# A change to a kernel

A Trainium2 kernel in raw Bass. Each change is traced through the code before it is run; then its result is given, and at the end why.

## The inputs

The reference program's inputs, by name, type and shape:

~~~text
x: float32 [6250, 256]
src: int32 [100000]
dst: int32 [100000]
L0_gnn_Wq: float32 [256, 256]
L0_gnn_bq: float32 [256]
L0_gnn_Wk: float32 [256, 256]
L0_gnn_bk: float32 [256]
L0_gnn_Wv: float32 [256, 256]
L0_gnn_bv: float32 [256]
L0_gnn_Wo: float32 [256, 256]
L0_gnn_bo: float32 [256]
L0_gnn_W1: float32 [256, 512]
L0_gnn_b1: float32 [512]
L0_gnn_W2: float32 [512, 256]
L0_gnn_b2: float32 [256]
L0_gnn_bn1_g: float32 [256]
L0_gnn_bn1_b: float32 [256]
L0_gnn_bn2_g: float32 [256]
L0_gnn_bn2_b: float32 [256]
L1_gnn_w1: float32 [256, 512]
L1_gnn_b1: float32 [512]
L1_gnn_eps1: float32 []
L1_gnn_w2: float32 [512, 512]
L1_gnn_b2: float32 [512]
L1_gnn_eps2: float32 []
L1_gnn_w3: float32 [512, 256]
L1_gnn_b3: float32 [256]
L1_gnn_eps3: float32 []
~~~

## The kernel

This version passes the check below. Parts that the changes do not touch are left out, as marked.

~~~python
import concourse.bass as bass
from concourse import mybir
from contextlib import ExitStack
import itertools
from collections import namedtuple
F32 = mybir.dt.float32
F32R = mybir.dt.float32r
BF16 = mybir.dt.bfloat16
I32 = mybir.dt.int32
ALU = mybir.AluOpType
ACT = mybir.ActivationFunctionType
AX = mybir.AxisListType
N = 6250
E = 100000
D = 256
HEADS = 8
DH = D // HEADS
DFF = 512
HID = 512
P = 128
NB = 125
BLOCKS = N // NB
PAIRS = BLOCKS // 2
NU = 2 * NB
UNITS = N // NU
UNIT_PAIRS = UNITS // 2
T = 17
RE = T * P
TW = D + HEADS
EPP = 800
EP = E // EPP
REC = 4
GATHERED = 16 * T
BIG = 1.0e30
# ... lines 35 to 37 left out
GD = 5
GB = NB // GD
CODES = BLOCKS * GD
CAP = 128
ROW = 16
ROWS = CAP // ROW
FAR = 1.0e6
OV = 32
CHUNK = NB
# ... lines 47 to 53 stand in the diff
PIECE = 4
HIGH = -4096
WAIT_REGISTERS = itertools.count()
def wait_apart(engine, sem, value, least):
    if not isinstance(value, int):
        held = engine.alloc_register(f"wait_value{next(WAIT_REGISTERS)}")
        engine.reg_mov(held, value)
# ... lines 61 to 65 left out
        self.engine, self.sem, self.n = engine, sem, 0
    def step(self, instruction):
        self.n += 1
        instruction.then_inc(self.sem, 1)
        self.engine.wait_ge(self.sem, self.n)
# ... lines 71 to 73 left out
        self.n = 0
def build(nc, x, src, dst, Wq, bq, Wk, bk, Wv, bv, Wo, bo, W1, b1, W2, b2, g1, be1, g2, be2,
          w1, c1, eps1, w2, c2, eps2, w3, c3, eps3, out):
    edges = nc.dram_tensor("edge_records", (E + RE, REC), I32).ap()
    table0 = nc.dram_tensor("table0", (N, TW), F32).ap()
    table1 = nc.dram_tensor("table1", (N, D), F32).ap()
    table2 = nc.dram_tensor("table2", (N, HID), F32).ap()
# ... lines 81 to 87 stand in the diff
    with ExitStack() as ctx:
        def sb(name, shape, dt=F32):
            return ctx.enter_context(nc.sbuf_tensor(name, shape, dt))
        banks = [ctx.enter_context(nc.psum_tensor(f"bank{n}", [P, 512], F32)) for n in range(8)]
        arena = sb("arena", [P, 2 * N])
        hT = arena[:, :].rearrange("p (k n) -> p k n", k=2)
        onehot = [sb(f"onehot{s}", [P, T, NB]) for s in range(2)]
        record = [sb(f"record{s}", [P, T, REC], I32) for s in range(2)]
        relative = [sb(f"relative{s}", [P, T]) for s in range(2)]
        identity = sb("identity", [P, P])
        identity_bf = sb("identity_bf", [P, P], BF16)
        column = sb("column", [P, NB])
        minus_base = sb("minus_base", [P, BLOCKS])
        zeros = sb("zeros", [P, 512], BF16)
        end_mask = sb("end_mask", [P, T])
        eps_ln = sb("eps_ln", [P, 1])
# ... lines 104 to 110 stand in the diff
        shift = sb("shift", [P, 2])
        spread = sb("spread", [P, 2])
        boT = sb("boT", [P, 2])
        b1T = sb("b1T", [P, 4])
        b2T = sb("b2T", [P, 2])
        bnT = sb("bnT", [P, 4, 2])
        c1T = sb("c1T", [P, 4])
        one_eps = sb("one_eps", [P, 3])
        early = ctx.enter_context(ExitStack())
        def early_sb(name, shape, dt=F32):
            return early.enter_context(nc.sbuf_tensor(name, shape, dt))
# ... lines 122 to 133 left out
            def sem(name):
                taken.append(nc.alloc_semaphore(name))
                return taken[-1]
            phase.callback(clear)
            return sem
        def first_store(engine, stored):
            n = next(spare_rows)
            engine.dma_start(spare[n:n + 1, :], identity[0:1, :]).then_inc(stored, 16)
        def block_rows(table, b):
            return table[bass.ds(b * NB, NB), :]
        def node_columns(k, b):
            return hT[:, k, bass.ds(b * NB, NB)]
        with ExitStack() as phase:
            sem = phase_semaphores(phase)
            loaded = sem("weights_loaded")
            dst_loaded = sem("dst_loaded")
            src_loaded = sem("src_loaded")
            edge_memset = sem("edge_memset")
            made = sem("constants_made")
            masks = sem("masks_made")
            records_made = sem("records_made")
# ... lines 155 to 208 stand in the diff
            def _(sp):
                sp.wait_ge(edge_memset, 1)
                sp.dma_start(dst_int[:, 1:EPP + 1], dst.rearrange("(p e) -> p e", e=EPP)).then_inc(dst_loaded, 16)
                dst_rows = dst.rearrange("(p e) -> p e", e=EPP)
                with nc.allow_non_contiguous_dma("one neighbour per partition"):
                    sp.dma_start(dst_int[1:EP, 0:1], dst_rows[0:EP - 1, EPP - 1:EPP]).then_inc(dst_loaded, 16)
                    sp.dma_start(dst_int[0:EP - 1, EPP + 1:EPP + 2], dst_rows[1:EP, 0:1]).then_inc(dst_loaded, 16)
                sp.dma_start(src_int, src.rearrange("(p e) -> p e", e=EPP)).then_inc(src_loaded, 16)
                for n, w in enumerate((Wq, Wk, Wv)):
                    sp.dma_start(wqkv_sb[:, :, n * D:(n + 1) * D], w.rearrange("(k p) n -> p k n", p=P)).then_inc(loaded, 16)
                for n, b in enumerate((bq, bk, bv)):
                    sp.dma_start(bqkv_sb[:, n * D:(n + 1) * D], b.partition_broadcast(NB)).then_inc(loaded, 16)
# ... lines 221 to 243 stand in the diff
            @block.scalar
            def _(act):
                with nc.allow_non_contiguous_dma("vectors of one value per channel"):
                    loads = [(boT[:, :], bo), (b1T[:, :], b1), (b2T[:, :], b2), (c1T[:, :], c1),
                             (bnT[:, 0, :], g1), (bnT[:, 1, :], be1), (bnT[:, 2, :], g2), (bnT[:, 3, :], be2)]
                    for tile, v in loads:
                        act.dma_start(tile, v.rearrange("(k p) -> p k", p=P)).then_inc(made, 16)
                    for n, e in enumerate((eps1, eps2, eps3)):
                        act.dma_start(eps_f[:, n:n + 1], e.partition_broadcast(P)).then_inc(made, 16)
                act.wait_ge(made, 16 * (len(loads) + 3))
            @block.gpsimd
            def _(pool):
                order = InOrder(pool, pool_order)
                order.step(pool.memset(identity[:, :], 0.0))
                pool.affine_select(out=identity[:, :], in_=identity[:, :], compare_op=ALU.not_equal, fill=1.0,
                                   base=0, pattern=[[-1, P]], channel_multiplier=1).then_inc(masks, 1)
                order.step(pool.memset(end_mask[:, :], 0.0))
                pool.affine_select(out=end_mask[:, :], in_=end_mask[:, :], compare_op=ALU.not_equal, fill=1.0,
                                   base=-(T - 1) - (P - 1), pattern=[[1, T]], channel_multiplier=1)
                pool.iota(column[:, :], pattern=[[1, NB]], base=0, channel_multiplier=0,
                          allow_small_or_imprecise_dtypes=True).then_inc(masks, 1)
                pool.iota(minus_base[:, :], pattern=[[-NB, BLOCKS]], base=0, channel_multiplier=0,
                          allow_small_or_imprecise_dtypes=True).then_inc(masks, 1)
# ... lines 267 to 280 stand in the diff
                dve.memset(dst_int, -1).then_inc(edge_memset, 1)
                order.step(dve.memset(tail, 0.0))
                order.step(dve.memset(tail[:, :, 1], BIG))
                order.step(dve.memset(pair_tail, -FAR))
# ... lines 285 to 312 stand in the diff
                order.step(dve.scalar_tensor_tensor(pair_all[:, :, 0], high_f[:, :], -float(NB), src_f[:, :], ALU.mult, ALU.add))
# ... lines 314 to 367 stand in the diff
            made = sem("d_made")
            lists_ready, lists_turned, lists_copied = sem("d_lists_ready"), sem("d_lists_turned"), sem("d_lists_copied")
            pair_ready, pair_summed, summed_read = sem("d_pair_ready"), sem("d_pair_summed"), sem("d_summed_read")
            stage_stored = [sem(f"d_stage_stored{k}") for k in range(2)]
            dve_order = sem("d_dve_order")
            def tile(name, shape, dt=F32):
                return phase.enter_context(nc.sbuf_tensor(f"d_{name}", shape, dt))
            HOT = 8
            fetched = tile("fetched", [P, CHUNKS_G, CAP, 2])
            flat = tile("flat", [CHUNK, 2, CAP])
            lists = tile("lists", [P, CHUNKS_G, 2, CHUNK])
            low_iota, code_iota = tile("low_iota", [P, P], BF16), tile("code_iota", [P, CODES], BF16)
            low_hot = [tile(f"low_hot{k}", [P, P], BF16) for k in range(HOT)]
            code_hot = [tile(f"code_hot{k}", [P, CODES], BF16) for k in range(HOT)]
            stage = [tile(f"stage{k}", [P, BLOCKS, NB], BF16) for k in range(2)]
            HALVES = [(g, min(g + 2, GB)) for g in range(0, GB, 2)]
            NH = len(HALVES)
            block = phase.enter_context(nc.Block())
            @block.gpsimd
            def _(pool):
                pool.iota(low_iota[:, :], pattern=[[1, P]], base=0, channel_multiplier=0,
                          allow_small_or_imprecise_dtypes=True).then_inc(made, 1)
                pool.iota(code_iota[:, :], pattern=[[1, CODES]], base=0, channel_multiplier=0,
                          allow_small_or_imprecise_dtypes=True).then_inc(made, 1)
                for c in range(CHUNKS_G):
                    for r in range(ROWS):
                        pool.indirect_dma_start(
                            out=fetched[:, c, r * ROW:(r + 1) * ROW, :].rearrange("p e k -> p (e k)"), out_offset=None, in_=pairs,
                            in_offset=bass.IndirectOffsetOnAxis(ap=group_rows[:, c, r:r + 1], axis=0),
                        ).then_inc(rows_fetched[c], 16)
            @block.sync
            def _(sp):
                for d in range(DENSE):
                    sp.wait_ge(summed_read, (d + 1) * NH)
                    sp.dma_start(adjacency[d, :, :], stage[d % 2][:, :, :].rearrange("p h n -> p (h n)")).then_inc(stage_stored[d % 2], 16)
                sp.wait_ge(stage_stored[0], 16 * (DENSE - DENSE // 2))
                sp.wait_ge(stage_stored[1], 16 * (DENSE // 2))
            @block.vector
            def _(dve):
                order = InOrder(dve, dve_order)
                dve.wait_ge(made, 2)
                for c in range(CHUNKS_G):
                    dve.wait_ge(rows_fetched[c], 16 * ROWS)
# ... lines 411 to 417 stand in the diff
                        if g >= HOT:
                            dve.wait_ge(pair_summed, g + 1 - HOT)
                        dve.tensor_scalar(low_hot[g % HOT][:, :], low_iota[:, :], lists[:, c, 0, k:k + 1], None, ALU.is_equal)
                        dve.tensor_scalar(code_hot[g % HOT][:, :], code_iota[:, :], lists[:, c, 1, k:k + 1], None,
                                          ALU.is_equal).then_inc(pair_ready, 1)
            @block.scalar
            def _(act):
                def copy_lists(c):
                    act.wait_ge(lists_turned, c + 1)
                    act.activation(lists[:, c, :, :].rearrange("p k g -> p (k g)"), banks[7][:, 0:2 * CHUNK], ACT.Copy).then_inc(lists_copied, 1)
                copy_lists(0)
                for d in range(DENSE):
                    if d >= 2:
                        act.wait_ge(stage_stored[d % 2], 16 * (d // 2))
                    for h, (g0, g1) in enumerate(HALVES):
                        act.wait_ge(pair_summed, d * GB + g1)
                        act.activation(stage[d % 2][:, :, GD * g0:GD * g1].rearrange("p h (g n) -> p g h n", n=GD),
                                       banks[(d * NH + h) % 7][:, 0:(g1 - g0) * CODES].rearrange("p (g h n) -> p g h n", h=BLOCKS, n=GD),
                                       ACT.Copy).then_inc(summed_read, 1)
                    if d % PER_CHUNK == PER_CHUNK - 1 and d < DENSE - 1:
                        copy_lists(d // PER_CHUNK + 1)
            @block.tensor
            def _(pe):
                for c in range(CHUNKS_G):
                    pe.wait_ge(lists_ready, c + 1)
                    if c:
                        pe.wait_ge(lists_copied, c)
                    for k in range(2):
                        last = pe.transpose(banks[7][:, k * CHUNK:(k + 1) * CHUNK], flat[:, k, :], identity[0:CHUNK, 0:CHUNK])
                    last.then_inc(lists_turned, 1)
                    for d in range(c * PER_CHUNK, (c + 1) * PER_CHUNK):
                        for h, (g0, g1) in enumerate(HALVES):
# ... lines 450 to 452 left out
                            for g in range(g0, g1):
                                at = d * GB + g
                                pe.wait_ge(pair_ready, at + 1)
                                pe.matmul(banks[n % 7][:, (g - g0) * CODES:(g - g0 + 1) * CODES], low_hot[at % HOT][:, :],
                                          code_hot[at % HOT][:, :], start=True, stop=True).then_inc(pair_summed, 1)
        with ExitStack() as phase:
# ... lines 459 to 461 left out
            def tiles(name, shape):
                return [phase.enter_context(nc.sbuf_tensor(f"{name}{s}", shape, F32)) for s in range(2)]
# ... lines 464 to 470 left out
            six, two = tiles("six", [NB, 6]), tiles("two", [NB, 2])
# ... lines 472 to 530 left out
            def _(act):
                with act.Fori(0, PAIRS) as i:
                    for s in range(2):
                        act.wait_ge(var_ready, i * 2 + s + 1)
                        act.activation(std[s][:, :], two[s][:, 1:2], ACT.Sqrt, bias=eps_ln[0:NB, :]).then_inc(std_ready, 1)
# ... lines 536 to 555 left out
        with ExitStack() as phase:
# ... lines 557 to 559 left out
            def tiles(name, shape, dt=F32):
                return [phase.enter_context(nc.sbuf_tensor(f"a_{name}{s}", shape, dt)) for s in range(2)]
# ... lines 562 to 621 left out
            def in_order_of_use(engine, one_round):
                def first(s, b):
# ... lines 624 to 640 left out
            def _(sp):
                rounds = counters(sp, "sp_rounds")
                def load_records(s, at):
                    sp.wait_ge(ends_ready[s], count_of(sp, rounds[s]) + 1)
                    sp.dma_start(record[s][:, :, :].rearrange("p j c -> p (j c)"),
                                 edges[bass.ds(at, RE), :].rearrange("(p j) c -> p (j c)", j=T)).then_inc(record_loaded[s], 16)
# ... lines 647 to 649 left out
            def _(pool):
                rounds = counters(pool, "pool_rounds")
                def gather(s, at):
                    before = count_of(pool, rounds[s])
                    wait_apart(pool, record_loaded[s], before * 16 + 16, 16)
                    for q, (j0, j1) in enumerate(QUARTERS):
                        wait_apart(pool, quarters_used[s], before * NQ + q + 1, 1)
                        for j in range(j0, j1):
                            pool.indirect_dma_start(
                                out=gathered0[s][:, j * TW:(j + 1) * TW], out_offset=None, in_=table0,
                                in_offset=bass.IndirectOffsetOnAxis(ap=record[s][:, j, 0:1], axis=0),
# ... lines 661 to 664 left out
            def _(dve):
# ... lines 666 to 686 left out
                flat = "p h j -> p (h j)"
# ... lines 688 to 700 left out
                def prepare_onehot(s):
                    dve.tensor_tensor(onehot_bf[s][:, :, :], column[:, :].unsqueeze(1).broadcast_to([P, T, NB]),
                                      relative[s][:, :].unsqueeze(2).broadcast_to([P, T, NB]), ALU.is_equal).then_inc(onehot_ready[s], 1)
# ... lines 704 to 714 left out
                def scan_partitions(s, r):
                    dve.wait_ge(tops_turned[s], r)
                    dve.wait_ge(bias_copied[s], r)
                    dve.tensor_tensor_scan(scanned[s][:, 1:P + 1], biasT[s][:, :], mix_ps[s][0:HEADS, 0:P],
                                           -BIG, ALU.add, ALU.max).then_inc(scan_ready[s], 1)
                def segment_maxima(s, r):
# ... lines 721 to 732 left out
                    dve.tensor_tensor(parts[:, 2, :, 0:HEADS], ends[s][:, :, :], parts[:, 1, :, 0:HEADS],
                                      ALU.subtract).then_inc(ends_ready[s], 1)
                def node_maxima(s, b, r):
                    own = scores[:, bass.ds(b, 1), :].rearrange("p o h -> p (o h)")
# ... lines 737 to 747 left out
                    dve.tensor_tensor(parts[:, 2, HEADS:2 * HEADS], tmp8[s][:, :], parts[:, 1, HEADS:2 * HEADS],
                                      ALU.subtract).then_inc(node_ready[s], 1)
# ... lines 750 to 757 left out
                def weigh(s, r):
                    rows = gathered0[s].rearrange("p (j c) -> p j c", c=TW)
                    values = rows[:, :, 0:D].rearrange("p j (h c) -> p j h c", c=DH)
                    dve.wait_ge(weights_ready[s], r)
                    for j0, j1 in QUARTERS:
                        dve.tensor_tensor(values[:, j0:j1], values[:, j0:j1],
                                          rows[:, j0:j1, D:TW].unsqueeze(3).broadcast_to([P, j1 - j0, HEADS, DH]),
                                          ALU.mult).then_inc(weighted[s], 1)
                def self_shift(s, i):
                    own = self_alpha[:, bass.ds(2 * i + s, 1), :].rearrange("p o h -> p (o h)")
                    dve.tensor_tensor(selfw[s][:, :], own, node_m[s][:, :], ALU.subtract).then_inc(self_shifted[s], 1)
# ... lines 769 to 772 left out
                def attend(s):
# ... lines 774 to 784 left out
                    dve.tensor_tensor(by_head(self_row[s][:, :]), by_head(self_row[s][:, :]), heads(tmp8[s][:, :]),
                                      ALU.mult).then_inc(attended[s], 1)
# ... lines 787 to 852 left out
            def _(act):
                rounds = counters(act, "act_rounds")
                act.wait_ge(tables_ready, 1)
                def begin_block(s, i):
                    b = 2 * i + s
                    act.wait_ge(block_done[s], i + 1)
                    act.dma_start(self_row[s][:, :], table0[bass.ds(b * NB, NB), 0:D]).then_inc(self_loaded[s], 16)
# ... lines 860 to 919 left out
            def _(pe):
# ... lines 921 to 935 left out
                def prepare(s, chunks):
                    before = count_of(pe, rounds[s])
                    if chunks[0] == 0:
                        pe.wait_ge(bias_ready[s], before + 1)
                        pe.transpose(mix_ps[s][0:HEADS, P:2 * P], bias[s][:, :], identity[:, :]).then_inc(bias_turned[s], 1)
# ... lines 941 to 949 left out
                def turn_tops(s, r):
                    pe.wait_ge(scan1_ready[s], r)
                    pe.transpose(mix_ps[s][0:HEADS, 0:P], local[s][:, :, T - 1], identity[:, :]).then_inc(tops_turned[s], 1)
                def turn_carries(s, r):
                    wait_apart(pe, scan_ready[s], r, 1)
                    pe.transpose(node_ps[s][:, 288:288 + HEADS], scanned[s][:, 0:P], identity[0:HEADS, 0:HEADS]).then_inc(carry_ready[s], 1)
# ... lines 956 to 1031 left out
        with ExitStack() as phase:
# ... lines 1033 to 1045 left out
            def _(dve):
# ... lines 1047 to 1051 left out
                def normalise(s, u):
                    for m in range(2):
                        dve.tensor_scalar(unit_columns(m, u), unit_columns(m, u), gain[:, m:m + 1], shift[:, m:m + 1],
                                          ALU.mult, ALU.add).then_inc(normed[s], 1)
# ... lines 1056 to 1115 left out
        with ExitStack() as phase:
# ... lines 1117 to 1119 left out
            def tiles(name, shape):
                return [phase.enter_context(nc.sbuf_tensor(f"g_{name}{s}", shape, F32)) for s in range(2)]
# ... lines 1122 to 1129 left out
            six, two, std = tiles("six", [NB, 6]), tiles("two", [NB, 2]), tiles("std", [NB, 1])
# ... lines 1131 to 1185 left out
            def _(act):
# ... lines 1187 to 1190 left out
                def deviation(s, i):
                    act.wait_ge(var_ready[s], i + 1)
                    act.activation(std[s][:, :], two[s][:, 1:2], ACT.Sqrt, bias=eps_ln[0:NB, :]).then_inc(std_ready[s], 1)
# ... lines 1194 to 1230 left out
        def mixed_layer(n, table):
            last_layer = n == 2
            k_tiles = D // P
            with ExitStack() as phase:
# ... lines 1235 to 1237 left out
                def tiles(name, shape, dt=F32, count=2):
                    return [phase.enter_context(nc.sbuf_tensor(f"l{n}_{name}{s}", shape, dt)) for s in range(count)]
# ... lines 1240 to 1260 left out
                def piece(rows, at, n):
                    return arena[0:rows, 2 * T * D + at:2 * T * D + at + n]
# ... lines 1263 to 1270 left out
                own = tiles("own", [NB, D])
# ... lines 1272 to 1284 left out
                    def step(b, j=0):
                        for stage, lag in stages:
                            if 0 <= b - lag < BLOCKS:
                                stage(place(b - lag, j))
# ... lines 1289 to 1355 left out
                def _(pool):
                    rounds, few = counters(pool, "pool_r"), counters(pool, "pool_f")
                    def gather_few(k):
                        lo, hi = edge_range(pool, k)
                        with pool.Fori(lo, hi, OV) as at:
                            before = few_of(pool, few[k.t])
                            wait_apart(pool, few_loaded[k.t], before * 16 + 16, 16)
                            pool.indirect_dma_start(
                                out=few_rows[k.t][:, :], out_offset=None, in_=table,
                                in_offset=bass.IndirectOffsetOnAxis(ap=few_record[k.t][:, 0:1], axis=0),
                            ).then_inc(few_gathered[k.t], 16)
                            pool.reg_add(few[k.t], few[k.t], 1)
                    def gather(k):
# ... lines 1369 to 1372 left out
                        with pool.Fori(lo, hi, RE) as at:
                            before = count_of(pool, rounds[k.t])
                            wait_apart(pool, record_loaded[k.t], before * 16 + 16, 16)
                            for q, (j0, j1) in enumerate(QUARTERS):
                                wait_apart(pool, quarters_used[k.t], before * NQ + q + 1, 1)
                                for j in range(j0, j1):
                                    pool.indirect_dma_start(
                                        out=gathered[k.t][:, j, :], out_offset=None, in_=table,
                                        in_offset=bass.IndirectOffsetOnAxis(ap=record[k.t][:, j, 0:1], axis=0),
# ... lines 1382 to 1594 left out
        def wide_layer(n, table, w):
            k_tiles = w // P
            with ExitStack() as phase:
# ... lines 1598 to 1600 left out
                def tiles(name, shape):
                    return [phase.enter_context(nc.sbuf_tensor(f"l{n}_{name}{s}", shape, F32)) for s in range(2)]
# ... lines 1603 to 1611 left out
                own, z = tiles("own", [NB, w]), tiles("z", [NB, w])
# ... lines 1613 to 1621 left out
                    def step(b, j=0):
                        for stage, lag in stages:
                            if 0 <= b - lag < BLOCKS:
                                stage((b - lag) % 2, j + (b - lag) // 2)
# ... lines 1626 to 1796 left out
~~~

## The check

Each version is built for the chip and then run in the instruction-level simulator with its race detector on. The run must end, and the outputs must be finite and agree with the reference within bounds. A version can fail by a data race, a semaphore race, a deadlock, NaN or inf, wrong values, a read of memory that it has not written, or a refusal by the build. The simulator fills memory that was never written with NaN and refuses most reads of bytes that still belong to an earlier tile.

## Change 1, to the kernel above

~~~diff
--- before.py
+++ after.py
@@ -47,7 +47,7 @@
 CHUNKS_G = 5
 PER_CHUNK = CHUNK // GB
 DENSE = BLOCKS // 2
-HIST = 200
+CUTS = 2 * CHUNKS_G + 1
 PARTS = [(0, 9), (9, 18), (18, 26), (26, 34), (34, 42), (42, 50)]
 PART = 9
 RING = 3
@@ -81,7 +81,6 @@
     table3 = nc.dram_tensor("table3", (N, D), F32).ap()
     x1 = nc.dram_tensor("x1", (N, D), F32).ap()
     pairs = nc.dram_tensor("pair_records", (E // ROW + ROWS, 2 * ROW), F32).ap()
-    group_info = nc.dram_tensor("group_info", (BLOCKS, GB, 2), F32).ap()
     adjacency = nc.dram_tensor("adjacency", (DENSE, P, BLOCKS * NB), BF16).ap()
     spare = nc.dram_tensor("spare", (16, P), F32).ap()
     spare_rows = iter(range(16))
@@ -104,7 +103,7 @@
         eps_bn = sb("eps_bn", [P, 1])
         first_edge = sb("first_edge", [1, BLOCKS + 1], I32)
         dense_ends = sb("dense_ends", [1, 2, BLOCKS], I32)
-        group_sb = sb("group_sb", [CHUNK, CHUNKS_G, 2])
+        code_base = sb("code_base", [CHUNK, CHUNKS_G])
         group_rows = sb("group_rows", [P, CHUNKS_G, ROWS], I32)
         moments = sb("moments", [P, 2, 2])
         gain = sb("gain", [P, 2])
@@ -155,54 +154,54 @@
             records_stored = sem("records_stored")
             dve_order = sem("dve_order")
             pool_order = sem("pool_order")
-            hist_ready = sem("hist_ready")
-            hist_used = sem("hist_used")
-            hist_summed = sem("hist_summed")
-            totals_ready = sem("totals_ready")
-            starts_ready = sem("starts_ready")
-            ends_made = sem("ends_made")
-            ends_turned = sem("ends_turned")
+            lasts_ready = sem("lasts_ready")
+            lasts_spread = sem("lasts_spread")
+            rows_ready = sem("rows_ready")
+            rows_found = [sem(f"rows_found{c}") for c in range(CUTS)]
+            cuts_ready = sem("cuts_ready")
+            cuts_summed = sem("cuts_summed")
             pair_made = sem("pair_made")
             pair_stored = sem("pair_stored")
-            info_made = sem("info_made")
-            info_stored = sem("info_stored")
-            info_loaded = sem("info_loaded")
-            first, second = arena[:, :], phase.enter_context(nc.sbuf_tensor("scratch", [P, 11600], F32))[:, :]
-            def part_of(at, n):
-                return first[:, at:at + n] if at + n <= 2 * N else second[:, at - 2 * N:at - 2 * N + n]
             def piece(at, n):
-                return part_of(at, n)[0:EP, :]
-            AT = [0, 15000]
-            classes = [piece(AT[k], (BLOCKS + GB) * HIST // 2).bitcast(BF16).rearrange("p (c e) -> p c e", e=HIST)
-                       for k in range(2)]
-            dst_int = piece(7500, EPP + 2).bitcast(I32)
-            dst_f = piece(8302, EPP + 2)
-            record_all = piece(9104, EPP * REC).rearrange("p (e c) -> p e c", c=REC)
-            compared = piece(22500, EPP)
-            src_int = piece(23300, EPP).bitcast(I32)
-            pair_all = piece(12500 + 0, 2 * EPP).rearrange("p (e c) -> p e c", c=2)
-            whole = piece(14100, EPP).bitcast(I32)
-            tail = part_of(12304, T * REC).rearrange("p (e c) -> p e c", c=REC)
-            eps_f = part_of(12372, 3)
-            pair_tail = part_of(12376, 2 * ROW)[0:ROWS, :]
+                return arena[0:EP, at:at + n]
+            dst_int = piece(0, EPP + 2).bitcast(I32)
+            dst_f = piece(802, EPP + 2)
+            record_all = piece(1604, EPP * REC).rearrange("p (e c) -> p e c", c=REC)
+            compared = piece(4804, EPP)
+            src_int = piece(5604, EPP).bitcast(I32)
+            whole = piece(6404, EPP).bitcast(I32)
+            pair_all = piece(7204, 2 * EPP).rearrange("p (e c) -> p e c", c=2)
+            tail = arena[:, 8804:8804 + T * REC].rearrange("p (e c) -> p e c", c=REC)
+            eps_f = arena[:, 8872:8875]
+            pair_tail = arena[0:ROWS, 8876:8876 + 2 * ROW]
             def early_tile(name, shape, dt=F32):
                 return phase.enter_context(nc.sbuf_tensor(name, shape, dt))
+            found = early_tile("found", [EP, CUTS, EPP], I32)
             group_f = early_tile("group_f", [EP, EPP])
-            block_bf = early_tile("block_bf", [EP, EPP], BF16)
-            local_bf = early_tile("local_bf", [EP, EPP], BF16)
             src_f = early_tile("src_f", [EP, EPP])
             high_f = early_tile("high_f", [EP, EPP])
-            before_mask = early_tile("before_mask", [BLOCKS, BLOCKS + 1])
-            group_base = early_tile("group_base", [BLOCKS, GB])
-            ones_g = early_tile("ones_g", [BLOCKS, GB])
-            hist = early_tile("hist", [BLOCKS, GB])
-            upto = early_tile("upto", [BLOCKS, GB])
-            starts = early_tile("starts", [BLOCKS, 1])
-            first_row = early_tile("first_row", [BLOCKS, GB], I32)
-            info = early_tile("info", [BLOCKS, GB, 2])
-            over = early_tile("over", [BLOCKS, GB])
-            over_block = early_tile("over_block", [BLOCKS, 2])
-            ends_block = early_tile("ends_block", [BLOCKS, 2])
+            all_ones = early_tile("all_ones", [EP, EP])
+            lasts = early_tile("lasts", [EP, EP])
+            below = early_tile("below", [EP, EPP])
+            node = early_tile("node", [EP, 4])
+            which = early_tile("which", [EP, 1], I32)
+            member = early_tile("member", [EP, 1])
+            same = early_tile("same", [EP, EP])
+            member_row = early_tile("member_row", [EP, EP])
+            in_order = early_tile("in_order", [EP, CHUNKS_G])
+            node_steps = early_tile("node_steps", [EP, CHUNKS_G])
+            code_steps = early_tile("code_steps", [EP, CHUNKS_G])
+            cut_at = early_tile("cut_at", [EP, CUTS])
+            cut_row = early_tile("cut_row", [EP, CUTS])
+            cut_row_int = early_tile("cut_row_int", [EP, CUTS], I32)
+            cut_count = early_tile("cut_count", [EP, CUTS])
+            first_row = early_tile("first_row", [EP, CHUNKS_G], I32)
+            first_row_f = early_tile("first_row_f", [EP, CHUNKS_G])
+            over = early_tile("over", [EP, CHUNKS_G])
+            over_all = early_tile("over_all", [EP, CHUNKS_G])
+            first_f = early_tile("first_f", [1, BLOCKS + 1])
+            over_row = early_tile("over_row", [1, DENSE])
+            ends_f = early_tile("ends_f", [1, 2, DENSE])
             row_steps = early_tile("row_steps", [P, ROWS])
             block = phase.enter_context(nc.Block())
             @block.sync
@@ -221,23 +220,15 @@
                 for tile, w in ((wo_sb, Wo), (wf1_sb, W1), (wf2_sb, W2)):
                     sp.dma_start(tile[:, :, :], w.rearrange("(k p) n -> p k n", p=P)).then_inc(loaded, 16)
                 n_loads = 9
+                sp.wait_ge(pair_made, 1)
+                sp.dma_start(pairs[0:E // ROW, :].rearrange("(p r) c -> p (r c)", p=EP),
+                             pair_all.rearrange("p e c -> p (e c)")).then_inc(pair_stored, 16)
+                sp.dma_start(pairs[E // ROW:E // ROW + ROWS, :], pair_tail).then_inc(pair_stored, 16)
                 sp.wait_ge(records_made, 1)
                 sp.dma_start(edges[0:E, :].rearrange("(p e) c -> p (e c)", e=EPP),
                              record_all.bitcast(I32).rearrange("p e c -> p (e c)")).then_inc(records_stored, 16)
                 sp.dma_start(edges[E:E + RE, :].rearrange("(p e) c -> p (e c)", e=T),
                              tail.bitcast(I32).rearrange("p e c -> p (e c)")).then_inc(records_stored, 16)
-                sp.wait_ge(pair_made, 1)
-                sp.dma_start(pairs[0:E // ROW, :].rearrange("(p r) c -> p (r c)", p=EP),
-                             pair_all.rearrange("p e c -> p (e c)")).then_inc(pair_stored, 16)
-                sp.dma_start(pairs[E // ROW:E // ROW + ROWS, :], pair_tail).then_inc(pair_stored, 16)
-                sp.wait_ge(info_made, 1)
-                sp.dma_start(group_info[:, :, :].rearrange("b g k -> b (g k)"),
-                             info[:, :, :].rearrange("b g k -> b (g k)")).then_inc(info_stored, 16)
-                sp.wait_ge(info_stored, 16)
-                with nc.allow_non_contiguous_dma("two values per group"):
-                    for d in range(DENSE):
-                        c, q = d // PER_CHUNK, d % PER_CHUNK
-                        sp.dma_start(group_sb[q * GB:(q + 1) * GB, c, :], group_info[2 * d + 1, :, :]).then_inc(info_loaded, 16)
                 sp.wait_ge(loaded, 16 * n_loads)
                 sp.wait_ge(records_stored, 32)
                 sp.wait_ge(pair_stored, 32)
@@ -267,14 +258,25 @@
                 pool.memset(zeros[:, :], 0.0).then_inc(masks, 1)
                 pool.memset(eps_ln[:, :], LN_EPS).then_inc(masks, 1)
                 pool.memset(eps_bn[:, :], BN_EPS).then_inc(masks, 1)
-                pool.iota(group_base[:, :], pattern=[[CODES, GB]], base=0, channel_multiplier=CODES * GB,
-                          allow_small_or_imprecise_dtypes=True).then_inc(masks, 1)
                 pool.iota(row_steps[:, :], pattern=[[1, ROWS]], base=0, channel_multiplier=0,
                           allow_small_or_imprecise_dtypes=True).then_inc(masks, 1)
-                pool.memset(ones_g[:, :], 1.0).then_inc(masks, 1)
-                order.step(pool.memset(before_mask[:, :], 1.0))
-                pool.affine_select(out=before_mask[:, :], in_=before_mask[:, :], compare_op=ALU.is_ge, fill=0.0,
-                                   base=-1, pattern=[[1, BLOCKS + 1]], channel_multiplier=-1).then_inc(masks, 1)
+                pool.memset(all_ones[:, :], 1.0).then_inc(masks, 1)
+                pool.iota(node[:, 0:1], pattern=[[0, 1]], base=0, channel_multiplier=1,
+                          allow_small_or_imprecise_dtypes=True).then_inc(masks, 1)
+                pool.iota(member_row[:, :], pattern=[[1, PER_CHUNK], [0, GB]], base=0, channel_multiplier=0,
+                          allow_small_or_imprecise_dtypes=True).then_inc(masks, 1)
+                pool.iota(in_order[:, :], pattern=[[1, CHUNKS_G]], base=0, channel_multiplier=0,
+                          allow_small_or_imprecise_dtypes=True).then_inc(masks, 1)
+                pool.iota(node_steps[:, :], pattern=[[2 * NB * PER_CHUNK, CHUNKS_G]], base=NB, channel_multiplier=GD,
+                          allow_small_or_imprecise_dtypes=True).then_inc(masks, 1)
+                pool.iota(code_steps[:, :], pattern=[[0, CHUNKS_G]], base=GB * CODES, channel_multiplier=CODES,
+                          allow_small_or_imprecise_dtypes=True).then_inc(masks, 1)
+                pool.wait_ge(rows_ready, 1)
+                for c in range(CUTS):
+                    pool.indirect_dma_start(
+                        out=found[:, c, :], out_offset=None, in_=dst.rearrange("(p e) -> p e", e=EPP),
+                        in_offset=bass.IndirectOffsetOnAxis(ap=cut_row_int[:, c:c + 1], axis=0),
+                    ).then_inc(rows_found[c], 16)
             @block.vector
             def _(dve):
                 order = InOrder(dve, dve_order)
@@ -285,28 +287,27 @@
                 dve.wait_ge(dst_loaded, 48)
                 order.step(dve.tensor_copy(dst_f, dst_int))
                 own = dst_f[:, 1:EPP + 1]
-                order.step(dve.tensor_scalar(whole, own, -float(NB // 2), 1.0 / NB, ALU.add, ALU.mult))
-                order.step(dve.tensor_copy(compared, whole))
-                order.step(dve.tensor_copy(block_bf[:, :], compared))
+                dve.wait_ge(masks, 11)
+                order.step(dve.tensor_scalar(lasts[:, :], identity[0:EP, 0:EP], own[:, EPP - 1:EPP], None, ALU.mult))
+                dve.sem_inc(lasts_ready, 1)
+                order.step(dve.tensor_scalar(which[:, :], node[:, 0:1], -float(GB // 2), 1.0 / GB, ALU.add, ALU.mult))
+                order.step(dve.tensor_copy(member[:, :], which[:, :]))
+                order.step(dve.tensor_scalar(node[:, 1:2], member[:, :], float(2 * NB - GB * GD), None, ALU.mult))
+                order.step(dve.tensor_scalar(node[:, 2:3], member[:, :], float(GB * CODES), None, ALU.mult))
+                order.step(dve.tensor_scalar(cut_at[:, 0:CHUNKS_G], node_steps[:, :], node[:, 1:2], None, ALU.add))
+                order.step(dve.tensor_scalar(cut_at[:, CHUNKS_G:2 * CHUNKS_G], cut_at[:, 0:CHUNKS_G], float(GD), None, ALU.add))
+                order.step(dve.tensor_scalar(cut_at[:, 2 * CHUNKS_G:CUTS], node[:, 0:1], float(NB), None, ALU.mult))
+                dve.wait_ge(lasts_spread, 1)
+                for c in range(CUTS):
+                    order.step(dve.tensor_scalar(below[:, 0:EP], banks[0][0:EP, 0:EP], cut_at[:, c:c + 1], 0.0, ALU.is_lt, ALU.add,
+                                                 accum_out=cut_row[:, c:c + 1]))
+                order.step(dve.tensor_scalar(cut_row[:, :], cut_row[:, :], float(EP - 1), None, ALU.min))
+                order.step(dve.tensor_copy(cut_row_int[:, :], cut_row[:, :]))
+                dve.sem_inc(rows_ready, 1)
+                order.step(dve.tensor_scalar(same[:, :], member_row[:, :], member[:, :], None, ALU.is_equal))
                 order.step(dve.tensor_scalar(whole, own, -float(GD // 2), 1.0 / GD, ALU.add, ALU.mult))
                 order.step(dve.tensor_copy(group_f[:, :], whole))
-                order.step(dve.scalar_tensor_tensor(local_bf[:, :], compared, -float(GB), group_f[:, :], ALU.mult, ALU.add))
-                for k in range(EPP // HIST):
-                    at = slice(k * HIST, (k + 1) * HIST)
-                    if k >= 2:
-                        dve.wait_ge(hist_used, k - 1)
-                    for c in range(BLOCKS):
-                        dve.tensor_scalar(classes[k % 2][:, c, :], block_bf[:, at], float(c), None, ALU.is_equal)
-                    for c in range(GB - 1):
-                        dve.tensor_scalar(classes[k % 2][:, BLOCKS + c, :], local_bf[:, at], float(c), None, ALU.is_equal)
-                    order.step(dve.tensor_scalar(classes[k % 2][:, BLOCKS + GB - 1, :], local_bf[:, at], float(GB - 1), None, ALU.is_equal))
-                    dve.sem_inc(hist_ready, 1)
-                order.step(dve.tensor_copy(record_all[:, :, 1], own))
-                order.step(dve.tensor_tensor(compared, own, dst_f[:, 0:EPP], ALU.not_equal))
-                order.step(dve.tensor_scalar(record_all[:, :, 2], compared, -BIG, None, ALU.mult))
-                order.step(dve.tensor_tensor(record_all[:, :, 3], own, dst_f[:, 2:EPP + 2], ALU.not_equal))
                 dve.wait_ge(src_loaded, 16)
-                dve.tensor_copy(record_all[:, :, 0].bitcast(I32), src_int).then_inc(records_made, 1)
                 order.step(dve.tensor_copy(src_f[:, :], src_int))
                 order.step(dve.tensor_scalar(whole, src_f[:, :], -float(NB // 2), 1.0 / NB, ALU.add, ALU.mult))
                 order.step(dve.tensor_copy(high_f[:, :], whole))
@@ -314,54 +315,54 @@
                 order.step(dve.scalar_tensor_tensor(compared, high_f[:, :], float(GD), own, ALU.mult, ALU.add))
                 order.step(dve.scalar_tensor_tensor(pair_all[:, :, 1], group_f[:, :], float(CODES - GD), compared, ALU.mult, ALU.add))
                 dve.sem_inc(pair_made, 1)
+                for c in range(CUTS):
+                    dve.wait_ge(rows_found[c], 16)
+                    order.step(dve.tensor_scalar(below[:, :], found[:, c, :], cut_at[:, c:c + 1], 0.0, ALU.is_lt, ALU.add,
+                                                 accum_out=cut_count[:, c:c + 1]))
+                order.step(dve.scalar_tensor_tensor(cut_count[:, :], cut_row[:, :], float(EPP), cut_count[:, :], ALU.mult, ALU.add))
+                begin, end = cut_count[:, 0:CHUNKS_G], cut_count[:, CHUNKS_G:2 * CHUNKS_G]
+                order.step(dve.tensor_scalar(first_row[:, :], begin, -float(ROW - 1) / 2, 1.0 / ROW, ALU.add, ALU.mult))
+                order.step(dve.tensor_copy(first_row_f[:, :], first_row[:, :]))
+                order.step(dve.scalar_tensor_tensor(over[:, :], first_row_f[:, :], -float(ROW), end, ALU.mult, ALU.add))
+                order.step(dve.tensor_scalar(over[:, :], over[:, :], float(CAP), None, ALU.is_gt))
+                dve.sem_inc(cuts_ready, 1)
+                order.step(dve.memset(group_rows[:, :, :], 0))
+                order.step(dve.tensor_tensor(group_rows[0:CHUNK, :, :], first_row_f[:, :].unsqueeze(2).broadcast_to([CHUNK, CHUNKS_G, ROWS]),
+                                             row_steps[0:CHUNK, :].unsqueeze(1).broadcast_to([CHUNK, CHUNKS_G, ROWS]), ALU.add))
+                dve.wait_ge(cuts_summed, 1)
+                order.step(dve.tensor_scalar(over_all[:, :], banks[1][0:EP, 0:CHUNKS_G], 1.0, FAR, ALU.min, ALU.mult))
+                order.step(dve.tensor_tensor(over_all[:, :], over_all[:, :], code_steps[:, :], ALU.add))
+                order.step(dve.scalar_tensor_tensor(over_all[:, :], in_order[:, :], float(2 * GB * PER_CHUNK * CODES), over_all[:, :],
+                                                    ALU.mult, ALU.add))
+                order.step(dve.tensor_scalar(code_base[:, :], over_all[:, :], node[:, 2:3], None, ALU.add))
+                order.step(dve.tensor_copy(first_f[:, :], banks[2][0:1, 0:BLOCKS + 1]))
+                order.step(dve.tensor_copy(first_edge[:, :], first_f[:, :]))
+                order.step(dve.tensor_scalar(over_row[:, :], banks[3][0:1, 0:DENSE], 1.0, None, ALU.min))
+                order.step(dve.memset(dense_ends[:, :, :], 0))
+                for e in range(2):
+                    edge_of = first_f[:, 1:BLOCKS + 1].rearrange("o (d k) -> o d k", k=2)[:, :, e]
+                    order.step(dve.scalar_tensor_tensor(ends_f[:, e, :], edge_of, -float(E), over_row[:, :], ALU.add, ALU.mult))
+                    order.step(dve.tensor_scalar(dense_ends[:, e, :].rearrange("o (d k) -> o d k", k=2)[:, :, 1], ends_f[:, e, :], float(E), None,
+                                                 ALU.add))
+                order.step(dve.tensor_copy(record_all[:, :, 1], own))
+                order.step(dve.tensor_tensor(compared, own, dst_f[:, 0:EPP], ALU.not_equal))
+                order.step(dve.tensor_scalar(record_all[:, :, 2], compared, -BIG, None, ALU.mult))
+                order.step(dve.tensor_tensor(record_all[:, :, 3], own, dst_f[:, 2:EPP + 2], ALU.not_equal))
+                dve.tensor_copy(record_all[:, :, 0].bitcast(I32), src_int).then_inc(records_made, 1)
                 dve.wait_ge(made, 16 * 11)
                 order.step(dve.tensor_scalar(one_eps[:, :], eps_f, 1.0, None, ALU.add))
-                dve.wait_ge(masks, 10)
-                dve.wait_ge(hist_summed, 1)
-                order.step(dve.tensor_copy(hist[:, :], banks[0][0:BLOCKS, 0:GB]))
-                order.step(dve.tensor_tensor_scan(upto[:, :], ones_g[:, :], hist[:, :], 0.0, ALU.mult, ALU.add))
-                dve.sem_inc(totals_ready, 1)
-                dve.wait_ge(starts_ready, 1)
-                order.step(dve.tensor_copy(first_edge[:, :], banks[1][0:1, 0:BLOCKS + 1]))
-                order.step(dve.tensor_copy(starts[:, :], banks[2][0:BLOCKS, 0:1]))
-                order.step(dve.tensor_tensor(over[:, :], upto[:, :], hist[:, :], ALU.subtract))
-                order.step(dve.tensor_scalar(over[:, :], over[:, :], starts[:, 0:1], -float(ROW - 1) / 2, ALU.add, ALU.add))
-                order.step(dve.tensor_scalar(first_row[:, :], over[:, :], 1.0 / ROW, None, ALU.mult))
-                order.step(dve.tensor_copy(info[:, :, 0], first_row[:, :]))
-                order.step(dve.scalar_tensor_tensor(over[:, :], info[:, :, 0], -float(ROW), upto[:, :], ALU.mult, ALU.add))
-                order.step(dve.tensor_scalar(over[:, :], over[:, :], starts[:, 0:1], float(CAP), ALU.add, ALU.is_gt))
-                order.step(dve.tensor_reduce(over_block[:, 0:1], over[:, :], op=ALU.max, axis=AX.X))
-                order.step(dve.tensor_scalar(over_block[:, 1:2], over_block[:, 0:1], FAR, None, ALU.mult))
-                order.step(dve.tensor_scalar(info[:, :, 1], group_base[:, :], over_block[:, 1:2], None, ALU.add))
-                dve.sem_inc(info_made, 1)
-                order.step(dve.tensor_scalar(ends_block[:, 0:1], starts[:, :], -float(E), over_block[:, 0:1], ALU.add, ALU.mult))
-                order.step(dve.tensor_scalar(ends_block[:, 1:2], upto[:, GB - 1:GB], starts[:, 0:1], -float(E), ALU.add, ALU.add))
-                order.step(dve.tensor_scalar(ends_block[:, 1:2], ends_block[:, 1:2], over_block[:, 0:1], None, ALU.mult))
-                order.step(dve.tensor_scalar(ends_block[:, :], ends_block[:, :], float(E), None, ALU.add))
-                dve.sem_inc(ends_made, 1)
-                order.step(dve.memset(group_rows[:, :, :], 0))
-                dve.wait_ge(ends_turned, 1)
-                order.step(dve.tensor_copy(dense_ends[:, :, :].rearrange("p k b -> p (k b)"), banks[3][0:1, 0:2 * BLOCKS]))
-                dve.wait_ge(info_loaded, 16 * DENSE)
-                order.step(dve.tensor_tensor(group_rows[0:CHUNK, :, :], group_sb[:, :, 0].unsqueeze(2).broadcast_to([CHUNK, CHUNKS_G, ROWS]),
-                                             row_steps[0:CHUNK, :].unsqueeze(1).broadcast_to([CHUNK, CHUNKS_G, ROWS]), ALU.add))
             @block.tensor
             def _(pe):
-                for k in range(EPP // HIST):
-                    pe.wait_ge(hist_ready, k + 1)
-                    for e in range(HIST):
-                        last = pe.matmul(banks[0][0:BLOCKS, 0:GB], classes[k % 2][:, 0:BLOCKS, e], classes[k % 2][:, BLOCKS:BLOCKS + GB, e],
-                                         start=(k == 0 and e == 0), stop=(k == EPP // HIST - 1 and e == HIST - 1))
-                    last.then_inc(hist_used if k < EPP // HIST - 1 else hist_summed, 1)
-                pe.wait_ge(masks, 10)
-                pe.wait_ge(totals_ready, 1)
-                pe.matmul(banks[1][0:1, 0:BLOCKS + 1], upto[:, GB - 1:GB], before_mask[:, :], start=True, stop=True)
-                pe.matmul(banks[2][0:BLOCKS, 0:1], before_mask[:, 0:BLOCKS], upto[:, GB - 1:GB], start=True, stop=True).then_inc(starts_ready, 1)
-                pe.wait_ge(ends_made, 1)
-                for k in range(2):
-                    last = pe.matmul(banks[3][0:1, k * BLOCKS:(k + 1) * BLOCKS], ends_block[:, k:k + 1], identity[0:BLOCKS, 0:BLOCKS],
-                                     start=True, stop=True)
-                last.then_inc(ends_turned, 1)
+                pe.wait_ge(masks, 11)
+                pe.wait_ge(lasts_ready, 1)
+                pe.matmul(banks[0][0:EP, 0:EP], all_ones[:, :], lasts[:, :], start=True, stop=True).then_inc(lasts_spread, 1)
+                pe.wait_ge(cuts_ready, 1)
+                pe.matmul(banks[1][0:EP, 0:CHUNKS_G], same[:, :], over[:, :], start=True, stop=True)
+                pe.matmul(banks[2][0:1, 0:BLOCKS + 1], cut_count[:, CUTS - 1:CUTS], identity[0:EP, 0:BLOCKS + 1], start=True, stop=True)
+                for c in range(CHUNKS_G):
+                    last = pe.matmul(banks[3][0:1, c * PER_CHUNK:(c + 1) * PER_CHUNK], over[:, c:c + 1],
+                                     same.rearrange("p (q g) -> p q g", g=GB)[:, :, 0], start=True, stop=True)
+                last.then_inc(cuts_summed, 1)
         with ExitStack() as phase:
             sem = phase_semaphores(phase)
             rows_fetched = [sem(f"d_rows_fetched{c}") for c in range(CHUNKS_G)]
@@ -411,7 +412,7 @@
                     if c:
                         dve.wait_ge(lists_turned, c)
                     order.step(dve.tensor_copy(flat[:, 0, :], fetched[0:CHUNK, c, :, 0]))
-                    dve.tensor_scalar(flat[:, 1, :], fetched[0:CHUNK, c, :, 1], group_sb[:, c, 1:2], None, ALU.subtract).then_inc(lists_ready, 1)
+                    dve.tensor_scalar(flat[:, 1, :], fetched[0:CHUNK, c, :, 1], code_base[:, c:c + 1], None, ALU.subtract).then_inc(lists_ready, 1)
                     dve.wait_ge(lists_copied, c + 1)
                     for k in range(CHUNK):
                         g = c * CHUNK + k
~~~

### Trace

1. Hunks in order.
- Constants: `HIST` goes and `CUTS = 2 * CHUNKS_G + 1 = 11` comes.
- DRAM: `group_info` removed.
- `group_sb [125, 5, 2]` becomes `code_base [125, 5]`.
- Setup phase: histogram semaphores and tiles out. `lasts_ready`, `lasts_spread`, `rows_ready`, `rows_found[11]`, `cuts_ready`, `cuts_summed` come in. The arena offsets are laid out anew, `scratch` is gone and `found` and many small tiles are new.
- Sync queue: pair stores move ahead of record stores, and the `group_info` round trip is removed.
- Pool: three mask writers out, six in, then eleven indirect DMAs into `found`.
- Vector: histogram replaced by cut search; PSUM banks 0 to 3 read.
- Tensor: new matmuls into banks 0 to 3.
- Dense phase: `code_base[:, c:c + 1]` replaces `group_sb[:, c, 1:2]`.

2. Arena layout. `dst_int` takes 0 to 802, `dst_f` 802 to 1604, `record_all` 1604 to 4804, `compared` 4804 to 5604, `src_int` 5604 to 6404, `whole` 6404 to 7204, `pair_all` 7204 to 8804, `tail` 8804 to 8872, `eps_f` 8872 to 8875, `pair_tail` 8876 to 8908. None overlap, and 8908 is below 12500. Space falls by 46400 bytes per partition for `scratch` and rises by 11 * 800 * 4 = 35200 for `found`, plus 3200 for `below` and a few tiles of 500 bytes. The total does not grow.

3. Sync queue. `pair_made` is raised before `records_made` on the Vector engine, and the queue waits in that same order. Does `pair_made` depend on the record store? Its chain needs `src_loaded`, `lasts_spread` and the masks only, so no cycle arises. `rows_ready` is raised by Vector before it waits on `rows_found`, and Tensor needs `lasts_ready`, which comes first. `cuts_ready` precedes `cuts_summed`. The handshakes are acyclic.

4. The mask counter. The Pool increments of `masks`, in order:
- `affine_select(out=identity...)` gives 1.
- `iota(column...)` gives 2.
- `iota(minus_base...)` gives 3.
- `memset(zeros...)` gives 4.
- `memset(eps_ln...)` gives 5.
- `memset(eps_bn...)` gives 6.
- Old code: `group_base` 7, `row_steps` 8, `ones_g` 9, `before_mask` 10. The old `wait_ge(masks, 10)` matches the full count.
- New code: `row_steps` 7, `all_ones` 8, `node` 9, `member_row` 10, `in_order` 11, `node_steps` 12, `code_steps` 13.
Both new waits are `wait_ge(masks, 11)`. So the threshold is met when `in_order` is complete, with `node_steps` and `code_steps` possibly still pending or in flight.

5. Who reads the last two? After `dve.wait_ge(masks, 11)`, Vector runs `tensor_scalar(lasts...)`, `which`, `member`, two multiplications into `node`, and then `tensor_scalar(cut_at[:, 0:CHUNKS_G], node_steps[:, :], node[:, 1:2], None, ALU.add)`. Is there another wait from Pool in between? The waits before it are `dst_loaded` 48 (sync queue) and `edge_memset` upstream of that, plus `dve_order` on Vector itself. None is raised by Pool. `lasts_spread` comes only after the read and is raised by Tensor, which itself waits on `masks` 11 and `lasts_ready`. `rows_found` is later still. So nothing orders the Pool write of `node_steps` before this Vector read.

6. Could Pool timing or queue order close it? The engines are independent and synchronise only through semaphores, as the Trainium skill's "Architecture — The Big Picture" says. Pool in-order execution orders 12 after 11, which is the wrong direction for this read. In time, the DMA of `dst` takes about 2 microseconds or more, so the iota may well have finished by then and the values may be right. That is luck of timing, and a race detector judges the order rather than the values. The finding stands: an unordered write and read of `node_steps`.

7. `code_steps` is read after `rows_found` waits. The indirect DMAs are issued by Pool after that iota, but issue order is not completion of an engine instruction; the page on the GPSIMD engine says that consecutive Pool instructions are not a barrier between cores. This is a second case. Step 5 meets the fault first.

8. `in_order` (11), `member_row` (10), `node` (9), `all_ones` (8), `row_steps` (7) and `identity` (1) are all covered by 11. Vector writes `node[:, 1:2]` and `node[:, 2:3]` after the wait on the Pool write of `node[:, 0:1]`; these are disjoint columns.

9. Index search. For c = 0, `below[:, 0:EP]` takes bank 0 compared with `cut_at[:, 0:1]`, and the sum gives the number of rows whose last value is below the cut. Bank 0 comes from `all_ones` by `lasts`, where `lasts` is the diagonal of last values, so every partition holds all 125 values. For c = 10, `cut_at` is p * 125, with the row clipped to 124. `found[:, c, :]` has 125 partitions of 800 int32, fetched with `cut_row_int[:, c:c + 1]`. Each `rows_found[c]` gets 16 from a single DMA, so each wait has one source.

10. Counts. `cut_count = 800 * cut_row + within`. For a cut above all values, the row is 124 and within is 800, giving 100000, which is right. Values stay below 2^24, so fp32 is exact there. Code base: for partition p with member q and g = p mod 5 of 5 groups (GB = 25: q = p // 25), `node_steps` is 1250 * c + 125 + 5p, plus 125 * q. With `PER_CHUNK` = 5 and 2 * NB * 5 = 1250, block d = 5c + q starts at 250d + 125 = 1250c + 250q + 125, and 5p = 125q + 5g with g up to 24. The sum agrees.

11. `same.rearrange("p (q g) -> p q g", g=GB)[:, :, 0]` gives 5 columns. `banks[3][0:1, c * 5:(c + 1) * 5]` has 5 columns, so they match. For `member_row`, the pattern `[[1, 5], [0, 25]]` gives 125 elements. The matmuls are fp32 into disjoint columns with start and stop each, so a later clear of bits does not disturb a finished group. The PSUM banks differ by consumer, and Vector reads after `cuts_summed`, raised on the last matmul; the TensorE page states that matmuls complete in program order.

12. The dense phase reads `code_base`, which is written on Vector in the earlier phase and followed by an ordered step. `group_rows` is written by Vector before the phase ends. The lines of `phase_semaphores` are partly left out, but that mechanism is unchanged.

13. Weighing. The handshakes, layout and arithmetic close. The open fault is `wait_ge(masks, 11)` where thirteen increments exist: `node_steps`, the twelfth, is read by Vector with no ordering. It holds on every schedule as a missing order, whatever the values turn out to be. A read of unwritten bytes would need Pool to run much later than the `dst` load, which is less likely. The forecast is a data race on `node_steps`.

Verdict before the run: it fails with a data race (chance of passing: 5 in 100).

### Result

The version failed with a data race.

~~~text
RaceCondition: Single-core race (core 0)
READ(node_steps) without proper synchronization with prior op WRITE(node_steps) which is Pool instruction #20, but this READ is only synchronized with Pool instructions through #19.
Prior Instruction I-111 :  PL Iota out=[dt.float32@node_steps_set:[[5, 125], [1, 5]]] pattern=[[1250, 5]] base=125 channel_multiplier=5  update:S[masks_made]++1
Current Instruction I-171 : DVE TensorScalarPtr wait:S[dve_order]>=9 out=[dt.float32@cut_at_set:[[11, 125], [1, 5]]] in=[dt.float32@node_steps_set:[[5, 125], [1, 5]], dt.float32@node_set+1:[[4, 125], [1, 1]]] op0=AluOpType.add reverse0=False op1=AluOpType.bypass reverse1=False apply_transpose=False is_tensor_scalar_addr=False is_scalar_tensor_tensor=False is_tensor_tensor_scan=False negate_second_output=False  update:S[dve_order]++1
~~~

## Trying a fix

Steps 4 and 5 found it: I-111 is the `node_steps` iota, Pool #20 and the twelfth increment of `masks`, while I-171, the `cut_at` read, is covered only through #19. A repair must count all thirteen increments; Tensor's stale 11 is corrected as well.

~~~diff
--- before.py
+++ after.py
@@ -288,5 +288,5 @@
                 order.step(dve.tensor_copy(dst_f, dst_int))
                 own = dst_f[:, 1:EPP + 1]
-                dve.wait_ge(masks, 11)
+                dve.wait_ge(masks, 13)
                 order.step(dve.tensor_scalar(lasts[:, :], identity[0:EP, 0:EP], own[:, EPP - 1:EPP], None, ALU.mult))
                 dve.sem_inc(lasts_ready, 1)
@@ -354,5 +354,5 @@
             @block.tensor
             def _(pe):
-                pe.wait_ge(masks, 11)
+                pe.wait_ge(masks, 13)
                 pe.wait_ge(lasts_ready, 1)
                 pe.matmul(banks[0][0:EP, 0:EP], all_ones[:, :], lasts[:, :], start=True, stop=True).then_inc(lasts_spread, 1)
~~~

At 13 the Vector wait covers the writers of `node_steps` and `code_steps`, so the reads of both are ordered. All thirteen increments stand ahead of `pool.wait_ge(rows_ready, 1)` in the Pool queue, so the higher count closes no cycle. The remaining risk is a fault further along the cut search that the first one hid; the counts and code bases recomputed from the lines agree, so a pass is likely. Chance of passing: 88 in 100.

The patched version passed the check.

The run confirms the handshakes and values with both waits at 13; the patched version was not run on a chip. The Vector edit cures the fault. "A repair must count all thirteen increments" is too strong: for the reported read a count of 12 would do, and 13 also covers `code_steps`. With the wait for 11 kept in front of `lasts`, which reads `identity`, a second wait, for 13, could stand just before the first `cut_at` write; that form was not run. The Tensor edit was not tested alone.

## Why change 1 failed

A semaphore wait covers a producer's instructions only up to the last increment that its value counts; the code and the message both show it. Before the change the wait for 10 equalled the full count of `masks`, so every Pool writer that raised it was covered.

The edit on Tensor is not needed for this fault: its Pool-written operands `all_ones` and `identity` come from increments 8 and 1, and its wait for `lasts_ready` already follows Vector's wait.

A chip has no such order either. The Trainium skill's "Architecture — The Big Picture" says engines synchronise only through semaphores and calls unsynchronised access a real hazard. Vector's wait for the `dst` loads may hide it there; no wrong result on a chip is shown.

The trace in hindsight. The forecast was right. Steps 4 and 5 decided it.

Step 3 is false in "needs `src_loaded`, `lasts_spread` and the masks only": the chain also passes `dve.wait_ge(dst_loaded, 48)`. No cycle follows from that.

Step 10 is false in "g = p mod 5 of 5 groups": `GB` is 25, so g = p mod 25 over 25 groups. Its sum 1250c + 250q + 125 + 5g still holds, but the label "Code base" is wrong for it: the sum is `cut_at`, the first node of each group.

Step 11 is false in "The PSUM banks differ by consumer" and, for bank 0, in "Vector reads after `cuts_summed`": Vector reads all four banks, and it reads bank 0 after `lasts_spread`, before `cuts_summed`. Both waits still cover the matmuls whose banks are read.

Step 12 leans on left-out lines of `phase_semaphores`.

Step 7's second case, `code_steps`, the thirteenth writer, was not reported. The patched version does not have it, since its wait is for 13.

To carry over. When a change adds or removes increments on a counting semaphore, number every increment in the producer's order and check that each waiter's value reaches the last write that it relies on, unless another wait already orders that write.
